# A change to a kernel

A Trainium2 kernel in Tile for eight cores. Each change is traced through the code before it is run; then its result is given, and at the end why.

## The inputs

From the reference program:

~~~python
kernel_name = 'mk_adaln_d1_jaxref_r8_dc369e'
~~~

The reference program's inputs, by name, type and shape, before any split over the cores:

~~~text
L0_attn_x: bfloat16 [16, 256, 128]
L0_attn_WQ_w: bfloat16 [128, 128]
L0_attn_WQ_b: bfloat16 [128]
L0_attn_WK_w: bfloat16 [128, 128]
L0_attn_WK_b: bfloat16 [128]
L0_attn_WV_w: bfloat16 [128, 128]
L0_attn_WV_b: bfloat16 [128]
L0_attn_Wo_w: bfloat16 [128, 128]
L0_attn_Wo_b: bfloat16 [128]
L0_ffn_router_w: bfloat16 [8, 128]
L0_ffn_w_fc: bfloat16 [8, 128, 512]
L0_ffn_b_fc: bfloat16 [8, 512]
L0_ffn_w_proj: bfloat16 [8, 512, 128]
L0_ffn_b_proj: bfloat16 [8, 128]
L0_c: bfloat16 [16, 128]
L0_wmod: bfloat16 [128, 768]
~~~

## The kernel

This version passes the check below.

~~~python
import numpy as np
from concourse import mybir
F32 = mybir.dt.float32
BF = mybir.dt.bfloat16
U32 = mybir.dt.uint32
I32 = mybir.dt.int32
AF = mybir.ActivationFunctionType
ALU = mybir.AluOpType
CORES = ("core_a", "core_b", "hbm")
def input_shard_spec():
    return {"L0_attn_x": (CORES, None, None), "L0_c": (CORES, None)}
def _consts():
    import ml_dtypes
    rmt = np.zeros((128, 128), np.float32)
    for e in range(128):
        h, d = divmod(e, 8)
        if d < 4:
            rmt[e, h * 8 + d + 4] = 1.0
        else:
            rmt[e, h * 8 + d - 4] = -1.0
    freq = 1.0 / 10000.0 ** (2.0 * np.arange(4, dtype=np.float32) / 8)
    ang = np.arange(256, dtype=np.float32)[:, None] * freq[None, :].astype(np.float32)
    cos, sin = np.cos(ang), np.sin(ang)
    d = np.arange(128) % 4
    bfc = np.concatenate([np.eye(128, dtype=np.float32), rmt, cos.T[d], sin.T[d]], 1).astype(ml_dtypes.bfloat16)
    head_in_tile = (np.arange(128) % 32) // 8
    hm = (head_in_tile[:, None] == np.arange(4)[None, :]).astype(np.float32)
    iota8 = np.tile(np.arange(8, dtype=np.float32)[None, :], (128, 2))
    f = np.concatenate([hm, iota8], 1).astype(np.float32)
    return np.ascontiguousarray(bfc), np.ascontiguousarray(f)
def kernel(tc, ins, outs):
    nc = tc.nc
    cb_np, cf_np = _consts()
    cb_d = nc.inline_tensor(cb_np, name="constb")
    cf_d = nc.inline_tensor(cf_np, name="constf")
    COUNT = int(np.float32(65536.0).view(np.int32))
    SPLIT = (0, 1, 2, 3)
    JOINT = (4, 5, 6, 7)
    with (
        tc.sbuf_pool(name="c", bufs=1) as cp,
        tc.sbuf_pool(name="w", bufs=2) as wp,
        tc.psum_pool(name="pm", bufs=1) as pm,
        tc.psum_pool(name="po", bufs=1) as po,
        tc.manual_schedule(),
    ):
        bqk2 = cp.tile([2, 128], BF, name="bqk2")
        nc.scalar.preload_act_table_set("natural_log_exp_and_others")
        epst = cp.tile([128, 1], F32, name="epst")
        nc.vector.memset(epst[:], 1e-5)
        x = cp.tile([128, 2, 2, 128], BF, name="x")
        xv = ins["L0_attn_x"].rearrange("b (p i) c -> p b (i c)", i=2)
        xd = x[:].rearrange("p b i c -> p b (i c)")
        xn = cp.tile([128, 2, 2, 128], BF, name="xn")
        xnv = ins["L0_attn_x"].rearrange("b (i p) c -> b p i c", p=128)
        ct = cp.tile([2, 128], BF, name="ct")
        cbt = cp.tile([128, 768], BF, name="cbt")
        wmod = cp.tile([128, 768], BF, name="wmod")
        wqk = cp.tile([128, 2, 128], BF, name="wqk")
        bvo2 = cp.tile([2, 128], BF, name="bvo2")
        cft = cp.tile([128, 20], F32, name="cft")
        wv = cp.tile([128, 128], BF, name="wv")
        wo = cp.tile([128, 128], BF, name="wo")
        rw = cp.tile([8, 128], BF, name="rw")
        bfr = cp.tile([32, 128], BF, name="bfr")
        bpj = cp.tile([8, 128], BF, name="bpj")
        wfc = cp.tile([128, 8, 512], BF, name="wfc")
        wpj = cp.tile([128, 8, 4, 128], BF, name="wpj")
        nc.gpsimd.dma_start(out=wmod[:], in_=ins["L0_wmod"][:, :])
        nc.sync.dma_start(out=ct[:], in_=ins["L0_c"][:, :])
        nc.sync.dma_start(out=xn[:, 0], in_=xnv[0])
        nc.sync.dma_start(out=cbt[:], in_=cb_d[:])
        nc.sync.dma_start(out=wqk[:, 1, :], in_=ins["L0_attn_WK_w"][:, :])
        nc.sync.dma_start(out=wqk[:, 0, :], in_=ins["L0_attn_WQ_w"][:, :])
        nc.sync.dma_start(out=xn[:, 1], in_=xnv[1])
        nc.sync.dma_start(out=cft[:], in_=cf_d[:])
        nc.sync.dma_start(out=wv[:], in_=ins["L0_attn_WV_w"][:, :])
        nc.sync.dma_start(out=wo[:], in_=ins["L0_attn_Wo_w"][:, :])
        for i, n in enumerate(("V", "o")):
            nc.sync.dma_start(out=bvo2[i : i + 1, :], in_=ins[f"L0_attn_W{n}_b"][:].unsqueeze(0))
        nc.sync.dma_start(out=xd, in_=xv)
        nc.sync.dma_start(out=rw[:], in_=ins["L0_ffn_router_w"][:, :])
        nc.sync.dma_start(out=bfr[:], in_=ins["L0_ffn_b_fc"].rearrange("e (k p) -> (e k) p", p=128))
        nc.sync.dma_start(out=bpj[:], in_=ins["L0_ffn_b_proj"][:, :])
        for h in range(2):
            nc.sync.dma_start(out=wfc[:, 4 * h : 4 * h + 4, :], in_=ins["L0_ffn_w_fc"][4 * h : 4 * h + 4].rearrange("e c h -> c e h"))
            nc.sync.dma_start(
                out=wpj[:, 4 * h : 4 * h + 4, :, :],
                in_=ins["L0_ffn_w_proj"][4 * h : 4 * h + 4].rearrange("e (k p) c -> p e k c", p=128),
            )
        rmt = cbt[:, 128:256]
        cosT = cbt[:, 256:512]
        sinT = cbt[:, 512:768]
        hm = cft[:, 0:4]
        iota8 = cft[:, 4:12]
        ones = cp.tile([128, 128], BF, name="ones")
        nc.vector.memset(ones[:], 1.0)
        idt = cp.tile([128, 128], BF, name="idt")
        nc.gpsimd.affine_select(
            out=idt[:], in_=ones[:], pattern=[[1, 128]], base=0, channel_multiplier=-1, compare_op=ALU.is_equal, fill=0.0
        )
        ident = idt[:]
        for i, n in enumerate(("Q", "K")):
            nc.gpsimd.dma_start(out=bqk2[i : i + 1, :], in_=ins[f"L0_attn_W{n}_b"][:].unsqueeze(0))
        zero = cp.tile([128, 288], BF, name="zero")
        vaug = cp.tile([128, 4, 16, 9], BF, name="vaug")
        nc.vector.memset(zero[:], 0.0)
        nc.vector.memset(zero[:].rearrange("p (a d) -> p a d", d=9)[:, :, 8:9], 1e-35)
        nc.vector.memset(vaug[:], 1.0)
        def layernorm(src, z, on_act):
            st = wp.tile([128, 2, 6], F32, name="st")
            mv = wp.tile([128, 2, 2], F32, name="mv")
            y = wp.tile([128, 2], F32, name="lny")
            v = wp.tile([128, 2], F32, name="lnv")
            t = wp.tile([128, 2], F32, name="lnt")
            for i in range(2):
                nc.vector.bn_stats(out=st[:, i, :], in_=src[:, i, :])
            yield
            for i in range(2):
                nc.vector.bn_aggr(out=mv[:, i, :], in_=st[:, i, :])
            if on_act:
                yield
                nc.scalar.activation(y[:], mv[:, :, 1], AF.Ln, bias=epst[:])
                nc.scalar.activation(y[:], y[:], AF.Exp, scale=-0.5)
                yield
            else:
                nc.vector.tensor_scalar(out=v[:], in0=mv[:, :, 1], scalar1=1e-5, scalar2=None, op0=ALU.add)
                yield
                nc.vector.tensor_scalar(
                    out=y[:].bitcast(I32), in0=v[:].bitcast(I32), scalar1=-0.5, scalar2=float(0x5F3759DF), op0=ALU.mult, op1=ALU.add
                )
                yield
            for _ in range(0 if on_act else 2):
                nc.vector.tensor_tensor(out=t[:], in0=y[:], in1=y[:], op=ALU.mult)
                yield
                nc.vector.scalar_tensor_tensor(out=t[:], in0=t[:], scalar=-0.5, in1=v[:], op0=ALU.mult, op1=ALU.mult)
                yield
                nc.vector.scalar_tensor_tensor(out=y[:], in0=t[:], scalar=1.5, in1=y[:], op0=ALU.add, op1=ALU.mult)
                yield
            for i in range(2):
                nc.vector.tensor_scalar(
                    out=z[:, i, :], in0=src[:, i, :], scalar1=mv[:, i, 0:1], scalar2=y[:, i : i + 1], op0=ALU.subtract, op1=ALU.mult
                )
        def run(g, n=None):
            k = 0
            for _ in g:
                k += 1
                if k == n:
                    return
        pp_ctx = tc.psum_pool(name="pp", bufs=1)
        pp = pp_ctx.__enter__()
        def stats(src):
            st = wp.tile([128, 2, 6], F32, name="st")
            mv = wp.tile([128, 2, 2], F32, name="mv")
            y = wp.tile([128, 2], F32, name="lny")
            for i in range(2):
                nc.vector.bn_stats(out=st[:, i, :], in_=src[:, i, :])
            yield mv, y
            for i in range(2):
                nc.vector.bn_aggr(out=mv[:, i, :], in_=st[:, i, :])
            yield
            nc.scalar.activation(y[:], mv[:, :, 1], AF.Ln, bias=epst[:])
            nc.scalar.activation(y[:], y[:], AF.Exp, scale=-0.5)
            yield
        def normalize(src, z, i, mv, y):
            nc.vector.tensor_scalar(
                out=z[:, i, :], in0=src[:, i, :], scalar1=mv[:, i, 0:1], scalar2=y[:, i : i + 1], op0=ALU.subtract, op1=ALU.mult
            )
        z0 = wp.tile([128, 2, 128], BF, name="z")
        z1 = wp.tile([128, 2, 128], BF, name="z")
        sg = cp.tile([128, 4, 2], F32, name="sg")
        sil = cp.tile([128, 2, 2], F32, name="sil")
        sp = cp.tile([128, 3, 2], BF, name="sp")
        mod = cp.tile([128, 6, 2], F32, name="mod")
        mod1 = cp.tile([128, 2, 2], F32, name="mod1")
        wqkT = cp.tile([128, 2, 256], BF, name="wqkT")
        bcol = cp.tile([128, 4], BF, name="bcol")
        bqk = cp.tile([128, 4], F32, name="bqk")
        hT = cp.tile([128, 2, 256], BF, name="hT")
        qm = cp.tile([128, 2, 4, 256], BF, name="qm")
        kT = cp.tile([128, 2, 256], BF, name="kT")
        wvT = cp.tile([128, 128], BF, name="wvT")
        rwT = cp.tile([128, 8], BF, name="rwT")
        bfc = cp.tile([128, 32], F32, name="bfc")
        pz = [pp.tile([128, 128], BF, name=f"pz{i}") for i in range(2)]
        pqk = pp.tile([128, 2, 256], F32, name="pqk", tag="QK")
        pmod = pp.tile([128, 2, 2], F32, name="pmod", tag="MK")
        pmod2 = po.tile([128, 4, 2], F32, name="pm2", tag="M")
        pk = [pp.tile([128, 256], F32, name="pk0")]
        pq = [pp.tile([128, 256], F32, name="pq0")]
        cos0 = cp.tile([128, 256], BF, name="cos0")
        sin0 = cp.tile([128, 256], BF, name="sin0")
        nc.gpsimd.tensor_scalar(out=cos0[:], in0=cosT, scalar1=hm[:, 0:1], scalar2=None, op0=ALU.mult)
        nc.gpsimd.tensor_scalar(out=sin0[:], in0=sinT, scalar1=hm[:, 0:1], scalar2=None, op0=ALU.mult)
        def modmm(js):
            for j in js:
                nt = 2 if j < 2 else 3
                for t in range(nt):
                    nc.tensor.matmul((pmod[:, j, :] if j < 2 else pmod2[:, j - 2, :]), lhsT=wmod[:, j * 128 : (j + 1) * 128], rhs=sp[:, t, :], start=(t == 0), stop=(t == nt - 1))
        pt = pm.tile([128, 2], BF, name="pA", tag="A")
        nc.tensor.transpose(pt[:], ct[:], ident[0:2, 0:2])
        nc.vector.tensor_scalar(out=sg[:, 0, :], in0=pt[:], scalar1=-1.0, scalar2=80.0, op0=ALU.mult, op1=ALU.min)
        nc.scalar.activation(sg[:, 1, :], sg[:, 0, :], AF.Exp)
        nc.vector.tensor_scalar(out=sg[:, 2, :], in0=sg[:, 1, :], scalar1=1.0, scalar2=None, op0=ALU.add)
        g0 = stats(xn[:, 0])
        nc.vector.reciprocal(sg[:, 3, :], sg[:, 2, :])
        s0 = next(g0)
        nc.vector.tensor_tensor(out=sil[:, 0, :], in0=sg[:, 3, :], in1=pt[:], op=ALU.mult)
        next(g0)
        next(g0)
        nc.vector.tensor_copy(sp[:, 0, :], sil[:, 0, :])
        nc.vector.tensor_tensor(out=sil[:, 1, :], in0=sil[:, 0, :], in1=sp[:, 0, :], op=ALU.subtract)
        nc.vector.tensor_copy(sp[:, 1, :], sil[:, 1, :])
        nc.vector.tensor_tensor(out=sp[:, 2, :], in0=sil[:, 1, :], in1=sp[:, 1, :], op=ALU.subtract)
        for i in range(2):
            normalize(xn[:, 0], z0, i, *s0)
        modmm((1, 0))
        for w in (1, 0):
            nc.tensor.matmul(pqk[:, w, :], lhsT=wqk[:, w, :], rhs=cbt[:, 0:256], start=True, stop=True)
        for i in range(2):
            nc.tensor.transpose(pz[i][:], z0[:, i, :], ident)
        pbc = pm.tile([128, 2], BF, name="pA", tag="A")
        nc.tensor.transpose(pbc[:], bqk2[:], ident[0:2, 0:2])
        modmm((2, 5, 3, 4))
        nc.vector.tensor_copy(mod[:, 0:2, :], pmod[:])
        nc.vector.tensor_scalar(out=mod1[:, 0, :], in0=pmod[:, 1, :], scalar1=1.0, scalar2=None, op0=ALU.add)
        nc.scalar.copy(wqkT[:, 1, :], pqk[:, 1, :])
        nc.vector.tensor_scalar(out=hT[:, 0, 0:128], in0=pz[0][:], scalar1=mod1[:, 0, 0:1], scalar2=mod[:, 0, 0:1], op0=ALU.mult, op1=ALU.add)
        nc.scalar.activation(hT[:, 0, 128:256], pz[1][:], AF.Identity, scale=mod1[:, 0, 0:1], bias=mod[:, 0, 0:1])
        nc.vector.tensor_copy(bcol[:, 0:2], pbc[:])
        nc.scalar.copy(wqkT[:, 0, :], pqk[:, 0, :])
        pbr = pm.tile([128, 8], F32, name="pA", tag="A")
        nc.tensor.matmul(pbr[:, 0:2], lhsT=ident, rhs=bcol[:, 0:2], start=True, stop=True)
        nc.tensor.matmul(pbr[:, 2:4], lhsT=rmt, rhs=bcol[:, 0:2], start=True, stop=True)
        g1 = stats(xn[:, 1])
        s1 = next(g1)
        nc.vector.tensor_copy(bqk[:], pbr[:, 0:4])
        nc.vector.tensor_copy(mod[:, 2:6, :], pmod2[:])
        gsg = cp.tile([128, 2, 2], F32, name="gsg")
        gv = cp.tile([128, 3, 2], F32, name="gv")
        dg = cp.tile([128, 6, 128], BF, name="dg")
        bvf = cp.tile([128, 2], F32, name="bvf")
        graw = mod[:].rearrange("p (a b) t -> p a b t", b=3)[:, :, 2, :]
        nc.gpsimd.tensor_scalar(out=gsg[:], in0=graw, scalar1=0.0, scalar2=2.0, op0=ALU.is_ge, op1=ALU.mult)
        nc.gpsimd.tensor_scalar(out=gsg[:], in0=gsg[:], scalar1=-1.0, scalar2=None, op0=ALU.add)
        next(g1)
        pk.append(pp.tile([128, 256], F32, name="pk1", tag="MK"))
        for r in range(2):
            nc.tensor.matmul(pk[r][:], lhsT=wqkT[:, 1, 128 * r : 128 * r + 128], rhs=hT[:, 0, :], start=True, stop=True)
        pq.append(pp.tile([128, 256], F32, name="pq1", tag="QK"))
        for r in range(2):
            nc.tensor.matmul(pq[r][:], lhsT=wqkT[:, 0, 128 * r : 128 * r + 128], rhs=hT[:, 0, :], start=True, stop=True)
        pwv = pm.tile([128, 170], BF, name="pA", tag="A")
        nc.tensor.transpose(pwv[:, 0:128], wv[:], ident)
        nc.tensor.transpose(pwv[:, 128:130], bvo2[:], ident[0:2, 0:2])
        nc.tensor.transpose(pwv[:, 130:138], rw[:], ident[0:8, 0:8])
        nc.tensor.transpose(pwv[:, 138:170], bfr[:], ident[0:32, 0:32])
        t1 = wp.tile([128, 256], BF, name="t1")
        t2 = wp.tile([128, 256], BF, name="t2")
        nc.vector.scalar_tensor_tensor(out=t1[:], in0=pk[0][:], scalar=bqk[:, 1:2], in1=cosT, op0=ALU.add, op1=ALU.mult)
        nc.vector.scalar_tensor_tensor(out=t2[:], in0=pk[1][:], scalar=bqk[:, 3:4], in1=sinT, op0=ALU.add, op1=ALU.mult)
        nc.gpsimd.tensor_tensor(out=kT[:, 0, :], in0=t1[:], in1=t2[:], op=ALU.add)
        nc.gpsimd.tensor_tensor(out=gv[:, 0:2, :], in0=graw, in1=gsg[:], op=ALU.mult)
        nc.gpsimd.tensor_scalar(out=gv[:, 0:2, :], in0=gv[:, 0:2, :], scalar1=0.25, scalar2=None, op0=ALU.max)
        nc.gpsimd.tensor_tensor(out=gv[:, 0:2, :], in0=gv[:, 0:2, :], in1=gsg[:], op=ALU.mult)
        q2 = wp.tile([128, 2, 256], BF, name="q2")
        u1 = wp.tile([128, 256], BF, name="u1")
        u2 = wp.tile([128, 256], BF, name="u2")
        nc.vector.scalar_tensor_tensor(out=u1[:], in0=pq[0][:], scalar=bqk[:, 0:1], in1=cos0[:], op0=ALU.add, op1=ALU.mult)
        nc.scalar.activation(q2[:, 1, :], pq[1][:], AF.Identity, bias=bqk[:, 2:3])
        nc.scalar.copy(wvT[:], pwv[:, 0:128])
        nc.scalar.activation(q2[:, 0, :], pq[0][:], AF.Identity, bias=bqk[:, 0:1])
        nc.scalar.copy(bvf[:], pwv[:, 128:130])
        nc.scalar.copy(rwT[:], pwv[:, 130:138])
        nc.scalar.copy(bfc[:], pwv[:, 138:170])
        nc.gpsimd.tensor_tensor(out=gv[:, 2, :], in0=gv[:, 0, :], in1=bvf[:, 1:2].broadcast_to([128, 2]), op=ALU.mult)
        nc.gpsimd.affine_select(
            out=dg[:], in_=gv[:].rearrange("p a b -> p (a b)").unsqueeze(2).broadcast_to([128, 6, 128]), pattern=[[0, 6], [1, 128]],
            base=0, channel_multiplier=-1, compare_op=ALU.is_equal, fill=0.0,
        )
        next(g1)
        pv = po.tile([128, 2, 128], F32, name="pA", tag="M")
        for i in range(2):
            nc.tensor.matmul(pv[:, i, :], lhsT=hT[:, 0, 128 * i : 128 * i + 128], rhs=wvT[:], start=True, stop=True)
        t1 = wp.tile([128, 256], BF, name="t1")
        t2 = wp.tile([128, 256], BF, name="t2")
        t3 = wp.tile([128, 256], BF, name="t3")
        nc.vector.tensor_tensor(out=u2[:], in0=q2[:, 1, :], in1=sin0[:], op=ALU.mult)
        nc.vector.tensor_tensor(out=qm[:, 0, 0, :], in0=u1[:], in1=u2[:], op=ALU.add)
        nc.vector.tensor_tensor(out=t1[:], in0=q2[:, 0, :], in1=cosT, op=ALU.mult)
        nc.vector.tensor_tensor(out=t2[:], in0=q2[:, 1, :], in1=sinT, op=ALU.mult)
        nc.vector.tensor_tensor(out=t3[:], in0=t1[:], in1=t2[:], op=ALU.add)
        def qmask(b, t, i):
            nc.vector.tensor_scalar(out=qm[:, b, i, :], in0=t[:], scalar1=hm[:, i : i + 1], scalar2=None, op0=ALU.mult)
        for i in range(2):
            normalize(xn[:, 1], z1, i, *s1)
        qmask(0, t3, 1)
        nc.vector.tensor_copy(vaug[:, 0:2, :, 0:8], pv[:].rearrange("p i (h d) -> p i h d", d=8))
        pp_ctx.__exit__(None, None, None)
        pb_ctx = tc.psum_pool(name="pb", bufs=3)
        pb = pb_ctx.__enter__()
        woT = cp.tile([128, 2, 128], BF, name="woT")
        xb = cp.tile([128, 2, 2, 128], F32, name="xb")
        gbB = cp.tile([128, 2, 128], F32, name="gbB")
        def pre1_h():
            p = pm.tile([128, 2, 128], BF, name="pA", tag="A")
            for i in range(2):
                nc.tensor.transpose(p[:, i, :], z1[:, i, :], ident)
            nc.vector.tensor_scalar(
                out=hT[:, 1, :].rearrange("c (i p) -> c i p", i=2), in0=p[:], scalar1=mod1[:, 0, 1:2], scalar2=mod[:, 0, 1:2],
                op0=ALU.mult, op1=ALU.add,
            )
        t4 = cp.tile([128, 256], BF, name="t4")
        def pre1_qk():
            pk = pm.tile([128, 2, 256], F32, name="pA", tag="A")
            ps = pb.tile([128, 2, 256], F32, name="s", tag="S")
            t = [wp.tile([128, 256], BF, name=f"t1{k}") for k in range(4)]
            for w, p in ((1, pk), (0, ps)):
                for r in range(2):
                    nc.tensor.matmul(p[:, r, :], lhsT=wqkT[:, w, 128 * r : 128 * r + 128], rhs=hT[:, 1, :], start=True, stop=True)
                for r, tab in enumerate((cosT, sinT)):
                    nc.vector.scalar_tensor_tensor(
                        out=t[2 * w + r][:], in0=p[:, r, :], scalar=bqk[:, 2 * r + w : 2 * r + w + 1], in1=tab, op0=ALU.add, op1=ALU.mult
                    )
            nc.vector.tensor_tensor(out=t4[:], in0=t[0][:], in1=t[1][:], op=ALU.add)
            nc.vector.tensor_tensor(out=kT[:, 1, :], in0=t[2][:], in1=t[3][:], op=ALU.add)
            qmask(1, t4, 0)
        def pre1_v():
            pv = pm.tile([128, 2, 128], F32, name="pA", tag="A")
            for i in range(2):
                nc.tensor.matmul(pv[:, i, :], lhsT=hT[:, 1, 128 * i : 128 * i + 128], rhs=wvT[:], start=True, stop=True)
            nc.vector.tensor_copy(vaug[:, 2:4, :, 0:8], pv[:].rearrange("p i (h d) -> p i h d", d=8))
        def prep_wo():
            p = pm.tile([128, 4, 128], F32, name="pA", tag="A")
            nc.tensor.matmul(p[:, 0:2, :], lhsT=wo[:], rhs=dg[:, 0:2, :], start=True, stop=True)
            nc.tensor.matmul(p[:, 2:4, :], lhsT=ones[:], rhs=dg[:, 4:6, :], start=True, stop=True)
            nc.vector.tensor_copy(woT[:], p[:, 0:2, :])
            for b in range(2):
                nc.vector.tensor_tensor(out=xb[:, b], in0=p[:, 2 + b, :].unsqueeze(1).broadcast_to([128, 2, 128]), in1=x[:, b], op=ALU.add)
            nc.vector.tensor_scalar(out=mod1[:, 1, :], in0=mod[:, 4, :], scalar1=1.0, scalar2=None, op0=ALU.add)
        def prep_gb():
            p = po.tile([128, 2, 128], F32, name="pg", tag="M")
            nc.tensor.matmul(p[:], lhsT=ones[:], rhs=dg[:, 2:4, :], start=True, stop=True)
            nc.vector.tensor_copy(gbB[:], p[:])
        x1 = cp.tile([128, 4, 128], F32, name="x1")
        rcs = cp.tile([128, 2, 2, 16], F32, name="rcs")
        okb = cp.tile([128, 64], BF, name="okb")
        flag = cp.tile([1, 1], F32, name="flag")
        mine0 = cp.tile([128, 258], BF, name="mine0")
        nc.gpsimd.memset(mine0[:, 256:258], 0.0)
        def judge_a():
            ok = wp.tile([128, 64], F32, name="ok")
            r = rcs[:].rearrange("p a b c -> p (a b c)")
            nc.gpsimd.tensor_scalar(out=ok[:], in0=r, scalar1=1e25, scalar2=None, op0=ALU.is_le)
            nc.gpsimd.tensor_scalar(out=okb[:], in0=r, scalar1=1e-33, scalar2=None, op0=ALU.is_ge)
            nc.gpsimd.tensor_tensor(out=okb[:], in0=okb[:], in1=ok[:], op=ALU.mult)
        def judge_b():
            okc = wp.tile([128, 1], F32, name="okc")
            nc.vector.tensor_reduce(out=okc[:], in_=okb[:], axis=mybir.AxisListType.X, op=ALU.add)
            nc.gpsimd.tensor_copy(mine0[:, 256:257], okc[:])
        def attention_max(b):
            o = cp.tile([128, 2, 16, 9], F32, name=f"osb{b}")
            for h in range(16):
                j, i = h // 4, h % 4
                rows = slice(32 * j, 32 * j + 32)
                ps = pm.tile([128, 2, 256], F32, name="pA", tag="A")
                for qt in range(2):
                    nc.tensor.matmul(
                        ps[:, qt, :], lhsT=qm[rows, b, i, 128 * qt : 128 * qt + 128], rhs=kT[rows, b, :], start=True, stop=True
                    )
                sm = wp.tile([128, 2, 256], F32, name="sm")
                dn = wp.tile([128, 2, 256], F32, name="dn")
                mx = wp.tile([128, 2], F32, name="mx")
                pe = wp.tile([128, 2, 256], BF, name="pe")
                nc.vector.tensor_scalar(out=sm[:], in0=ps[:], scalar1=SC, scalar2=None, op0=ALU.mult)
                nc.gpsimd.affine_select(
                    out=sm[:], in_=sm[:], pattern=[[128, 2], [-1, 256]], base=0, channel_multiplier=1, compare_op=ALU.is_ge, fill=-1e30
                )
                nc.vector.tensor_reduce(out=mx[:], in_=sm[:], axis=mybir.AxisListType.X, op=ALU.max)
                nc.vector.tensor_tensor(out=sm[:], in0=sm[:], in1=mx[:].unsqueeze(2).broadcast_to([128, 2, 256]), op=ALU.subtract)
                nc.scalar.activation(sm[:], sm[:], AF.Tanh, scale=0.5)
                nc.vector.tensor_scalar(out=dn[:], in0=sm[:], scalar1=-1.0, scalar2=1.0, op0=ALU.mult, op1=ALU.add)
                nc.vector.reciprocal(dn[:], dn[:])
                nc.vector.scalar_tensor_tensor(out=pe[:], in0=sm[:], scalar=1.0, in1=dn[:], op0=ALU.add, op1=ALU.mult)
                pt_ = po.tile([128, 2, 2, 128], BF, name="pA", tag="M")
                for qt in range(2):
                    for kt in range(2):
                        nc.tensor.transpose(pt_[:, qt, kt, :], pe[:, qt, 128 * kt : 128 * kt + 128], ident)
                pT = wp.tile([128, 2, 2, 128], BF, name="pTm")
                nc.vector.tensor_copy(pT[:], pt_[:])
                y = po.tile([128, 2, 9], F32, name="pA", tag="M")
                for qt in range(2):
                    for kt in range(2):
                        nc.tensor.matmul(
                            y[:, qt, :], lhsT=pT[:, qt, kt, :], rhs=vaug[:, 2 * b + kt, h, :], start=(kt == 0), stop=(kt == 1)
                        )
                nc.vector.tensor_copy(o[:, :, h, :], y[:])
            return o
        h2T = cp.tile([128, 4, 128], BF, name="h2T")
        comb = cp.tile([128, 4, 8], F32, name="comb")
        acc = cp.tile([128, 4, 128], F32, name="acc")
        def mid(b, o, on_act=False):
            bs = slice(2 * b, 2 * b + 2)
            rc = rcs[:, b]
            nc.vector.reciprocal(rc, o[:, :, :, 8])
            yield
            on = wp.tile([128, 2, 16, 8], BF, name="on")
            nc.vector.tensor_tensor(
                out=on[:], in0=o[:, :, :, 0:8], in1=rc.unsqueeze(3).broadcast_to([128, 2, 16, 8]), op=ALU.mult,
            )
            yield
            p = po.tile([128, 2, 128], BF, name="pA", tag="M")
            for i in range(2):
                nc.tensor.transpose(p[:, i, :], on[:, i].rearrange("p h d -> p (h d)"), ident)
            oT = wp.tile([128, 256], BF, name="oT")
            nc.vector.tensor_scalar(
                out=oT[:].rearrange("p (i q) -> p i q", i=2), in0=p[:], scalar1=bvf[:, 0:1], scalar2=None, op0=ALU.add
            )
            yield
            py = po.tile([128, 2, 128], F32, name="pA", tag="M")
            for i in range(2):
                nc.tensor.matmul(py[:, i, :], lhsT=oT[:, i:256:2], rhs=woT[:, b, :], start=True, stop=True)
            x1b = x1[:, bs, :]
            nc.vector.tensor_tensor(out=x1b, in0=py[:], in1=xb[:, b], op=ALU.add)
            z = wp.tile([128, 2, 128], BF, name="z")
            for _ in layernorm(x1b, z, on_act):
                yield
            yield
            p = po.tile([128, 2, 128], BF, name="pA", tag="M")
            for i in range(2):
                nc.tensor.transpose(p[:, i, :], z[:, i, :], ident)
            yield
            nc.vector.tensor_scalar(
                out=h2T[:, bs, :], in0=p[:], scalar1=mod1[:, 1, b : b + 1], scalar2=mod[:, 3, b : b + 1], op0=ALU.mult, op1=ALU.add
            )
            yield
        def route(b, ppool=None, ptag="A"):
            bs = slice(2 * b, 2 * b + 2)
            pl = (ppool or pm).tile([128, 2, 8], F32, name="pA", tag=ptag)
            for i in range(2):
                nc.tensor.matmul(pl[:, i, :], lhsT=h2T[:, 2 * b + i, :], rhs=rwT[:], start=True, stop=True)
            m8 = wp.tile([128, 2, 8], F32, name="m8")
            ix = wp.tile([128, 2, 8], U32, name="ix")
            ixf = wp.tile([128, 2, 8], F32, name="ixf")
            gg = wp.tile([128, 2, 2], F32, name="gg")
            df = wp.tile([128, 2, 2], F32, name="df")
            lg = wp.tile([128, 2, 8], F32, name="lg")
            tg = wp.tile([128, 2, 2], F32, name="tg")
            c2 = wp.tile([128, 2, 2, 8], F32, name="c2")
            cbb = wp.tile([128, 2, 8], BF, name="cbb")
            nc.vector.tensor_copy(lg[:], pl[:])
            yield
            for i in range(2):
                nc.vector.max(m8[:, i, :], lg[:, i, :])
            yield
            nc.vector.tensor_tensor(out=df[:, :, 0], in0=m8[:, :, 0], in1=m8[:, :, 1], op=ALU.subtract)
            nc.vector.tensor_tensor(out=df[:, :, 1], in0=m8[:, :, 1], in1=m8[:, :, 0], op=ALU.subtract)
            yield
            for i in range(2):
                nc.vector.max_index(ix[:, i, :], m8[:, i, :], lg[:, i, :])
            yield
            nc.vector.tensor_copy(ixf[:], ix[:])
            yield
            nc.vector.tensor_tensor(
                out=c2[:], in0=iota8.unsqueeze(1).unsqueeze(1).broadcast_to([128, 2, 2, 8]),
                in1=ixf[:, :, 0:2].unsqueeze(3).broadcast_to([128, 2, 2, 8]), op=ALU.is_equal,
            )
            yield
            nc.scalar.activation(tg[:], df[:], AF.Tanh, scale=0.5)
            yield
            nc.vector.tensor_scalar(out=gg[:], in0=tg[:], scalar1=0.5, scalar2=0.5, op0=ALU.mult, op1=ALU.add)
            yield
            nc.vector.tensor_tensor(out=c2[:], in0=c2[:], in1=gg[:].unsqueeze(3).broadcast_to([128, 2, 2, 8]), op=ALU.mult)
            yield
            nc.vector.tensor_tensor(out=comb[:, bs, :], in0=c2[:, :, 0, :], in1=c2[:, :, 1, :], op=ALU.add)
            nc.gpsimd.tensor_copy(cbb[:], comb[:, bs, :])
            yield
            pc = pm.tile([8, 2, 128], BF, name="pA", tag="A")
            for i in range(2):
                nc.tensor.transpose(pc[:, i, :], cbb[:, i, :], ident)
            cT8 = wp.tile([8, 2, 128], BF, name="cT8")
            nc.vector.tensor_copy(cT8[:], pc[:])
            yield
            pa = pm.tile([128, 2, 128], F32, name="pA", tag="A")
            for i in range(2):
                nc.tensor.matmul(pa[:, i, :], lhsT=cT8[:, i, :], rhs=bpj[:], start=True, stop=True)
            nc.vector.tensor_copy(acc[:, bs, :], pa[:])
        SC = 1.0 / np.sqrt(8.0).item()
        os_ = {}
        pts = {}
        def scores(g, filler=None):
            b, i = g // 4, g % 4
            s = [pb.tile([128, 2, 512], F32, name="s", tag="S") for _ in range(2)]
            for jp in range(2):
                if jp and filler:
                    filler()
                for j in (2 * jp, 2 * jp + 1):
                    rows = slice(32 * j, 32 * j + 32)
                    nc.tensor.matmul(
                        s[jp][:, j % 2, 0:384].rearrange("p (g q) -> p g q", q=128)[:, 0:3:2, :], lhsT=kT[rows, b, 0:128],
                        rhs=qm[rows, b, i, :].rearrange("p (g q) -> p g q", q=128), start=True, stop=False,
                    )
                for j in (2 * jp, 2 * jp + 1):
                    rows = slice(32 * j, 32 * j + 32)
                    nc.tensor.matmul(s[jp][:, j % 2, 128:256], lhsT=kT[rows, b, 128:256], rhs=qm[rows, b, i, 128:256], start=False, stop=True)
            return s
        def softmax(n, s):
            pT = wp.tile([128, 2, 3, 128], BF, name="pT", bufs=6)
            nc.scalar.activation(pT[:], s[:, :, 0:384].rearrange("p j (g q) -> p j g q", q=128), AF.Exp, scale=SC)
            nc.gpsimd.affine_select(
                out=pT[:, :, 0:2, :], in_=pT[:, :, 0:2, :], pattern=[[0, 2], [0, 2], [1, 128]], base=0, channel_multiplier=-1,
                compare_op=ALU.is_ge, fill=0.0,
            )
            pts[n] = pT
        def pv_mm(n):
            b, i, jp = n // 8, (n % 8) // 2, n % 2
            if n % 8 == 0:
                os_[b] = (po if b == 0 else pm).tile([128, 2, 16, 9], F32, name="o", tag="M" if b == 0 else "A")
                nc.tensor.matmul(
                    os_[b][:].rearrange("p i h d -> p (i h d)"), lhsT=ones[:], rhs=zero[:], start=True, stop=False, skip_group_check=True
                )
            o, pT = os_[b], pts.pop(n)
            for jj in range(2):
                h = 4 * (2 * jp + jj) + i
                for qt, g, kt in ((1, 2, 0), (0, 0, 0), (1, 1, 1)):
                    nc.tensor.matmul(
                        o[:, qt, h, :], lhsT=pT[:, jj, g, :], rhs=vaug[:, 2 * b + kt, h, :], start=False, stop=(g == 1), skip_group_check=True
                    )
        def step(g):
            next(g, None)
        s_next = scores(0)
        pre1_h()
        qmask(0, t3, 2)
        qmask(0, t3, 3)
        m0 = None
        for g in range(8):
            s_cur = s_next
            softmax(2 * g, s_cur[0])
            if g == 7:
                run(m0, 1)
            softmax(2 * g + 1, s_cur[1])
            if g == 7:
                nc.scalar.preload_act_table_set("gelu_apprx_tanh_and_others")
            if g + 1 < 8:
                s_next = scores(g + 1, {3: prep_wo, 6: lambda: run(m0, 2)}.get(g))
            if g == 0:
                pre1_qk()
                continue
            if g == 1:
                pv_mm(0)
            if g == 5:
                run(m0, 1)
            if g:
                pv_mm(2 * g - 1)
            if g == 4:
                m0 = mid(0, os_[0], on_act=True)
                run(m0, 2)
            elif g == 7:
                run(m0, 3)
            pv_mm(2 * g)
            if g == 1:
                pre1_v()
                for i in range(1, 4):
                    qmask(1, t4, i)
        pb_ctx.__exit__(None, None, None)
        pf_ctx = tc.psum_pool(name="pf", bufs=4)
        pb = pf_ctx.__enter__()
        py_ctx = tc.psum_pool(name="py", bufs=2)
        pyp = py_ctx.__enter__()
        units = [(e, 0, 2) for e in SPLIT] + [(e, 0, 4) for e in JOINT] + [(e, 2, 2) for e in SPLIT]
        def fc(u, q, f=None):
            e, t0, nt = units[u]
            n = nt * 128
            per = 512 // n
            rhs = h2T[:, t0 : t0 + nt, :].rearrange("c t p -> c (t p)")
            if f is None:
                f = pb.tile([128, per, n], F32, name="f", tag="S")
            for k in range(per):
                kk = per * q + k
                nc.tensor.matmul(f[:, k, :], lhsT=wfc[:, e, 128 * kk : 128 * kk + 128], rhs=rhs, start=True, stop=True)
            return f
        def banks(u):
            return units[u][2]
        gs_ = {}
        def gelu(u, q, f):
            e, t0, nt = units[u]
            n = nt * 128
            per = 512 // n
            if q == 0:
                gs_[u] = wp.tile([128, 4, n], BF, name=f"g{nt}", bufs=3)
            for k in range(per):
                kk = per * q + k
                nc.scalar.activation(gs_[u][:, kk, :], f[:, k, :], AF.Gelu_apprx_tanh, bias=bfc[:, 4 * e + kk : 4 * e + kk + 1])
        LAST = {len(SPLIT) + len(JOINT) - 1: 0, len(units) - 1: 1}
        wg = cp.tile([128, 2, 4, 128], BF, name="wg")
        accx = cp.tile([128, 4, 128], F32, name="accx")
        def gate_weights(b):
            e = units[[u for u in LAST if LAST[u] == b][0]][0]
            nc.gpsimd.tensor_tensor(
                out=wg[:, b], in0=wpj[:, e], in1=gbB[:, b, :].unsqueeze(1).broadcast_to([128, 4, 128]), op=ALU.mult
            )
        def proj(u):
            e, t0, nt = units[u]
            g = gs_.pop(u)
            ys = []
            for t in range(t0, t0 + nt, 2):
                py = (pyp if t == t0 else po).tile([128, 2, 128], F32, name="y", tag="Y" if t == t0 else "M")
                gated = LAST.get(u) == t // 2
                for i in range(2):
                    j = t - t0 + i
                    for k in range(4):
                        nc.tensor.matmul(
                            py[:, i, :], lhsT=g[:, k, 128 * j : 128 * j + 128], rhs=wg[:, t // 2, k, :] if gated else wpj[:, e, k, :],
                            start=(k == 0), stop=(k == 3),
                        )
                ys.append((t, gated, py))
            return ys
        def gate_acc(b):
            bs = slice(2 * b, 2 * b + 2)
            nc.vector.tensor_tensor(
                out=accx[:, bs, :], in0=acc[:, bs, :], in1=gbB[:, b, :].unsqueeze(1).broadcast_to([128, 2, 128]), op=ALU.mult
            )
            nc.vector.tensor_tensor(out=accx[:, bs, :], in0=accx[:, bs, :], in1=x1[:, bs, :], op=ALU.add)
        def combine(u, ys):
            e = units[u][0]
            for t0, gated, py in ys:
                for i in range(2):
                    t = t0 + i
                    nc.vector.scalar_tensor_tensor(
                        out=mines[t // 2][:, 128 * i : 128 * i + 128] if gated else acc[:, t, :], in0=py[:, i, :],
                        scalar=comb[:, t, e : e + 1], in1=(accx if gated else acc)[:, t, :], op0=ALU.mult, op1=ALU.add,
                    )
                if gated:
                    everys[t0 // 2] = send(t0 // 2, mines[t0 // 2], t0 // 2)
        mines = [mine0, cp.tile([128, 256], BF, name="mine1")]
        everys = {}
        pid = nc.sync.partition_id()
        ov = outs[0].rearrange("(r b) (p i) c -> b p r (i c)", r=8, i=2)
        def send(b, mine, tag):
            bs = slice(2 * b, 2 * b + 2)
            n = mine.shape[1]
            every = cp.tile([128, 8, n], BF, name=f"every{tag}")
            with tc.collective(replica_groups=[list(range(8))], shared_outs=[every[:]], sems=1) as cc:
                (recv,) = cc.sems
                inc = cc.remote_dma_broadcast_einops(every[:], mine[:], remote_sem=recv, repeat="R p f -> S p R f")
                cc.wait_inc(recv, inc, acquire=[every[:]])
            with tc.If(pid == 0):
                nc.sync.dma_start(out=ov[b], in_=every[:, :, 0:256])
            return every
        def redo():
            for b in range(2):
                o = attention_max(b)
                for g in (mid(b, o), route(b)):
                    run(g)
                bs = slice(2 * b, 2 * b + 2)
                for e in range(8):
                    g = wp.tile([128, 4, 256], BF, name="g2", bufs=3)
                    for q in range(2):
                        f = pm.tile([128, 2, 256], F32, name="pA", tag="A")
                        for k in range(2):
                            kk = 2 * q + k
                            nc.tensor.matmul(
                                f[:, k, :], lhsT=wfc[:, e, 128 * kk : 128 * kk + 128], rhs=h2T[:, bs, :].rearrange("c t p -> c (t p)"),
                                start=True, stop=True,
                            )
                            nc.scalar.activation(g[:, kk, :], f[:, k, :], AF.Gelu_apprx_tanh, bias=bfc[:, 4 * e + kk : 4 * e + kk + 1])
                    y = po.tile([128, 2, 128], F32, name="pA", tag="M")
                    for i in range(2):
                        for k in range(4):
                            nc.tensor.matmul(
                                y[:, i, :], lhsT=g[:, k, 128 * i : 128 * i + 128], rhs=wpj[:, e, k, :], start=(k == 0), stop=(k == 3)
                            )
                    for i in range(2):
                        t = 2 * b + i
                        nc.vector.scalar_tensor_tensor(
                            out=acc[:, t, :], in0=y[:, i, :], scalar=comb[:, t, e : e + 1], in1=acc[:, t, :], op0=ALU.mult, op1=ALU.add
                        )
                mine = cp.tile([128, 256], BF, name=f"mine{2 + b}")
                gate_acc(b)
                nc.vector.tensor_copy(mine[:].rearrange("p (i c) -> p i c", i=2), accx[:, bs, :])
                send(b, mine, 2 + b)
        flow = [(u, q) for u in range(len(units)) for q in range(banks(u))]
        nsp = 2 * len(SPLIT)
        fs = {}
        def act(k):
            gelu(*flow[k], fs.pop(k))
        def pre(k):
            if k < len(flow):
                fs[k] = fc(*flow[k])
        run(m0)
        pv_mm(15)
        pre(0)
        m1 = mid(1, os_[1])
        run(m1, 1)
        r0 = route(0, pyp, "Y")
        run(m1, 1)
        step(r0)
        pre(1)
        judge_a()
        run(r0, 2)
        run(m1, 1)
        pre(2)
        run(r0, 2)
        run(m1, 1)
        pre(3)
        act(0)
        pre(4)
        step(r0)
        act(1)
        pre(5)
        for n in range(9):
            if n == 1:
                step(r0)
            if n in (3, 5, 7):
                step(r0)
            run(m1, 1)
        act(2)
        py0 = proj(0)
        pre(6)
        act(3)
        pre(7)
        run(r0, 1)
        run(m1, 1)
        run(m1)
        act(4)
        run(r0)
        pre(8)
        act(5)
        r1 = route(1, po, "M")
        step(r1)
        pre(9)
        py1 = proj(1)
        act(6)
        pre(10)
        combine(0, py0)
        act(7)
        pre(11)
        run(r1, 2)
        py2 = proj(2)
        combine(1, py1)
        run(r1, 3)
        act(8)
        pre(12)
        py3 = proj(3)
        combine(2, py2)
        act(9)
        pre(13)
        act(10)
        step(r1)
        run(r1, 3)
        pre(14)
        prep_gb()
        act(11)
        pre(15)
        act(12)
        pre(16)
        run(r1, 1)
        combine(3, py3)
        act(13)
        pre(17)
        run(r1)
        judge_b()
        gate_weights(0)
        gate_weights(1)
        combine(4, proj(4))
        for k in range(14, len(flow)):
            u, q = flow[k]
            act(k)
            pre(k + 4)
            if q == banks(u) - 1:
                combine(u, proj(u))
                if u + 1 in LAST:
                    gate_acc(LAST[u + 1])
        p = pm.tile([1, 8], F32, name="pA", tag="A")
        nc.tensor.matmul(p[:], lhsT=ones[:, 0:1], rhs=everys[0][:, :, 256], start=True, stop=True)
        nc.vector.tensor_reduce(out=flag[:], in_=p[:], axis=mybir.AxisListType.X, op=ALU.add)
        ok = nc.values_load(flag[:].bitcast(I32))
        with tc.If(ok != COUNT, preferred_fallthrough_block=False):
            redo()
        py_ctx.__exit__(None, None, None)
        pf_ctx.__exit__(None, None, None)
~~~

## The check

Each version is built for the chip and then run in the instruction-level simulator with its race detector on. The run must end, and the outputs must be finite and agree with the reference within bounds. A version can fail by a data race, a semaphore race, a deadlock, NaN or inf, wrong values, a read of memory that it has not written, or a refusal by the build. The simulator fills memory that was never written with NaN and refuses most reads of bytes that still belong to an earlier tile. Tile gives a tile its slot at its first write; tiles of one tag take their slots in the order in which the code first writes them, while other ready work may be reordered; a deadlock over slots is found when the kernel is built.

## Change 1, to the kernel above

~~~diff
--- before.py
+++ after.py
@@ -106,36 +106,17 @@
         nc.vector.memset(zero[:], 0.0)
         nc.vector.memset(zero[:].rearrange("p (a d) -> p a d", d=9)[:, :, 8:9], 1e-35)
         nc.vector.memset(vaug[:], 1.0)
-        def layernorm(src, z, on_act):
+        def layernorm(src, z):
             st = wp.tile([128, 2, 6], F32, name="st")
             mv = wp.tile([128, 2, 2], F32, name="mv")
             y = wp.tile([128, 2], F32, name="lny")
-            v = wp.tile([128, 2], F32, name="lnv")
-            t = wp.tile([128, 2], F32, name="lnt")
             for i in range(2):
                 nc.vector.bn_stats(out=st[:, i, :], in_=src[:, i, :])
             yield
             for i in range(2):
                 nc.vector.bn_aggr(out=mv[:, i, :], in_=st[:, i, :])
-            if on_act:
-                yield
-                nc.scalar.activation(y[:], mv[:, :, 1], AF.Ln, bias=epst[:])
-                nc.scalar.activation(y[:], y[:], AF.Exp, scale=-0.5)
-                yield
-            else:
-                nc.vector.tensor_scalar(out=v[:], in0=mv[:, :, 1], scalar1=1e-5, scalar2=None, op0=ALU.add)
-                yield
-                nc.vector.tensor_scalar(
-                    out=y[:].bitcast(I32), in0=v[:].bitcast(I32), scalar1=-0.5, scalar2=float(0x5F3759DF), op0=ALU.mult, op1=ALU.add
-                )
-                yield
-            for _ in range(0 if on_act else 2):
-                nc.vector.tensor_tensor(out=t[:], in0=y[:], in1=y[:], op=ALU.mult)
-                yield
-                nc.vector.scalar_tensor_tensor(out=t[:], in0=t[:], scalar=-0.5, in1=v[:], op0=ALU.mult, op1=ALU.mult)
-                yield
-                nc.vector.scalar_tensor_tensor(out=y[:], in0=t[:], scalar=1.5, in1=y[:], op0=ALU.add, op1=ALU.mult)
-                yield
+            nc.gpsimd.tensor_scalar(out=y[:], in0=mv[:, :, 1], scalar1=1e-5, scalar2=-0.5, op0=ALU.add, op1=ALU.pow)
+            yield
             for i in range(2):
                 nc.vector.tensor_scalar(
                     out=z[:, i, :], in0=src[:, i, :], scalar1=mv[:, i, 0:1], scalar2=y[:, i : i + 1], op0=ALU.subtract, op1=ALU.mult
@@ -398,7 +379,7 @@
         h2T = cp.tile([128, 4, 128], BF, name="h2T")
         comb = cp.tile([128, 4, 8], F32, name="comb")
         acc = cp.tile([128, 4, 128], F32, name="acc")
-        def mid(b, o, on_act=False):
+        def mid(b, o):
             bs = slice(2 * b, 2 * b + 2)
             rc = rcs[:, b]
             nc.vector.reciprocal(rc, o[:, :, :, 8])
@@ -422,7 +403,7 @@
             x1b = x1[:, bs, :]
             nc.vector.tensor_tensor(out=x1b, in0=py[:], in1=xb[:, b], op=ALU.add)
             z = wp.tile([128, 2, 128], BF, name="z")
-            for _ in layernorm(x1b, z, on_act):
+            for _ in layernorm(x1b, z):
                 yield
             yield
             p = po.tile([128, 2, 128], BF, name="pA", tag="M")
@@ -535,8 +516,6 @@
         for g in range(8):
             s_cur = s_next
             softmax(2 * g, s_cur[0])
-            if g == 7:
-                run(m0, 1)
             softmax(2 * g + 1, s_cur[1])
             if g == 7:
                 nc.scalar.preload_act_table_set("gelu_apprx_tanh_and_others")
@@ -552,7 +531,7 @@
             if g:
                 pv_mm(2 * g - 1)
             if g == 4:
-                m0 = mid(0, os_[0], on_act=True)
+                m0 = mid(0, os_[0])
                 run(m0, 2)
             elif g == 7:
                 run(m0, 3)
@@ -707,12 +686,12 @@
         step(r0)
         act(1)
         pre(5)
-        for n in range(9):
-            if n == 1:
-                step(r0)
-            if n in (3, 5, 7):
-                step(r0)
-            run(m1, 1)
+        run(m1, 1)
+        step(r0)
+        step(r0)
+        run(m1, 1)
+        step(r0)
+        step(r0)
         act(2)
         py0 = proj(0)
         pre(6)
~~~

### Trace

1. The diff, hunk by hunk.
 - `layernorm` loses its `on_act` argument, the `lnv` and `lnt` tiles, the ScalarE Ln/Exp branch, and the VectorE bit-trick with its two Newton rounds. It gains one `nc.gpsimd.tensor_scalar` from `mv[:, :, 1]` to `y`, with ops add and pow. Buffers: `wp` tags `mv` and `lny`.
 - `mid` loses `on_act`, and its call becomes `layernorm(x1b, z)`.
 - In the attention loop the `run(m0, 1)` between the two `softmax` calls of `g == 7` goes.
 - `m0 = mid(0, os_[0])` drops the keyword.
 - The nine-trip loop over `m1` and `r0` becomes two `run(m1, 1)` and four `step(r0)`.
 - No semaphore, PSUM tag or shape changes directly. The generator positions do.

2. Does a caller still pass the removed argument? `layernorm` is called only in `mid`. `mid` is called as `mid(0, os_[0])`, `mid(1, os_[1])` and, in `redo`, `mid(b, o)`. All three match the new signature. `stats` is separate and still uses `epst`, so that tile keeps its readers.

3. Yields of the new `mid`:
 - 1 after `rc`, 2 after `on`, 3 after `oT`.
 - Then `py`, `x1b` and `bn_stats`, with 4.
 - Then `bn_aggr` and pow, with 5.
 - Then both normalizing `tensor_scalar` into `z`, with 6.
 - Then the transposes, with 7, and `h2T`, with 8.

 The old `on_act` path had one more yield between aggregation and Ln/Exp's end (9 in all). The old VectorE path had 9 inside `layernorm`, hence 15 in all.

4. Does `m0` still reach `h2T` before its readers?
 - `g == 4` runs 2, to yield 2. `g == 5` runs 1, to yield 3.
 - The filler of `scores(7)` at `g == 6` runs 2, to yield 5, so `y` is written there.
 - At `g == 7`, `run(m0, 3)` goes through yields 6, 7 and 8, so `h2T[:, 0:2, :]` is written. The later `run(m0)` only ends the generator.
 - Old count: 2, 3, 5, then the removed 1 to 6, then 3 to 9, the same final place.

 The first reader, `pre(0)`, comes after `run(m0)`. Closed by the count 8.

5. Does `m1` still line up?
 - Before the replaced loop it has run 1, 1, 1, 1, so it stands at yield 4 (`bn_stats` done).
 - Old: nine more, to 13, the yield after normalization. New: two more, to 6, the yield after normalization.
 - Later `run(m1, 1)` does the transposes (7), and `run(m1)` writes `h2T[:, 2:4, :]` and ends.

 The readers `route(1, po, "M")` and units with `t0 + nt = 4` come afterwards; the first joint unit is flow index 8, and `pre(8)` follows `run(m1)`. The order holds.

6. Does `r0` keep its count? Before the loop: `step` 1, `run` 2, `run` 2, `step` 1, giving yield 6 (`c2` equality). The old loop stepped at n = 1, 3, 5, 7; four steps reach yield 10 (`comb` and `cbb`). The new text has four steps as well: tanh 7, `gg` 8, product 9, `comb` 10. Then `run(r0, 1)` builds `cT8`, and `run(r0)` writes `acc[:, 0:2, :]`, ahead of `combine(0, py0)`. A lost step would have left `acc` unwritten; none is lost.

7. Could the PSUM tags swap their order? On `po` tag `M`, `m1` first writes its `p` and `py` before yield 4, and the transposes' `p` after `proj(0)`. `proj(0)` uses `pyp` only, since unit 0 has `nt` 2. `r0` uses `pm` tag `A` at yield 10 to 11. The sequence of first writes per tag is as before, since the moved span (yields 4 to 6) allocates no PSUM.

8. SBUF slots. `lny` has two slots. Writers in order: `g0`, `g1`, `m0`, `m1`, then two in `redo`. The write for `m0` follows the reads by `normalize(xn[:, 0], ...)`; that for `m1` follows `normalize(xn[:, 1], ...)`. `z` turns over the same way. Removing `lnv` and `lnt` only frees space.

9. Is the new operand legal on GpSimd? The input `mv[:, :, 1]` is fp32 SBUF, [128, 2], step 2 elements (8 bytes). The output `y` is fp32 SBUF [128, 2]. No PSUM operand, which the Trainium skill's GPSIMD page forbids. Scalars are immediates. Whether that engine takes pow is not stated by the Trainium skill; the kernel uses two-op `tensor_scalar` with arithmetic there already (`is_ge`, `mult`), and nothing printed refuses pow. This stays a residual doubt.

10. Ordering across engines. `bn_aggr` on VectorE writes `mv`, the pow reads it on Pool, and VectorE reads `y` as a pointer scalar. Tile tracks these tile accesses and places the waits; they lie outside any critical section. Each core reads only partitions it owns, and its producer is VectorE, so the GpSimd-to-GpSimd stale read of the skill does not arise.

11. Can the Pool queue stall in a circle? At `g == 6` the pow is traced inside `scores(7)`, behind the `affine_select` of softmax 12 and 13 and ahead of those of 14 and 15. It needs `bn_aggr`, which needs `py`, whose matmuls precede it on TensorE. For its PSUM slots `scores(7)` waits at most for the exponentials of 11 and 12, issued earlier. Every edge points backwards in program order. For `m1` the pow precedes the `cbb` copy, and its producer chain again is earlier.

12. Values. The result is (var + 1e-5) to the power -0.5, the same quantity that Ln/Exp or Newton gave. Variance is not negative, so the base is at least about 1e-5 and the result at most about 316: no NaN. With Ln and its Exp gone, the only later activations before the gelu preload are softmax Exp, in the set loaded at the start.

13. Weighing. The schedule counts agree at every consumer, tag order is unchanged, and the dependencies are plain tile accesses. The riskiest new access is Pool's pow into `y`, read as `scalar2=y[:, i : i + 1]`; it is written before yield 5 and read after it, with a tracked dependency. The remaining doubt is builder acceptance of pow on that engine. A pass is forecast.

Verdict before the run: it passes the check (chance of passing: 87 in 100).

### Result

The version was refused by the build.

~~~text
AssertionError: tensor_scalar on nc.gpsimd: op0=add and op1=pow must each be one of bypass, add, subtract, mult, max, min, is_equal, is_gt, is_ge, is_le, is_lt, the Pool engine's TENSOR_SCALAR op set (neuron-cc: NCC_IXCG966 "Instruction engine check failed (Pool)"; a bit-vector op pair is a Vector-engine-only form there, NCC_IBIR766). not_equal and the bit-vector ops run on nc.vector.tensor_scalar; divide, pow, mod and abs_max on neither engine's tensor_scalar
~~~

## Trying a fix

The builder checks both ops of `tensor_scalar` on `nc.gpsimd` against a fixed list. The new line in `layernorm` gives `op0=ALU.add`, which is listed, and `op1=ALU.pow`, which is not. The message adds that pow runs on neither engine's `tensor_scalar`, so moving the line to VectorE would not cure it. Step 9 left the op as a doubt, but judged that nothing refused it. No other printed line uses pow. A repair has to supply (var + 1e-5) to the power -0.5 from accepted ops inside the same yield span. VectorE can form `v` and the bit-trick seed exactly as the passing kernel did. Pool can then run two Newton rounds with mult and add only. This keeps one path without `on_act`, Pool's share of the work, the ScalarE branch removed and the shorter schedule. Ln/Exp for `m1` would follow the gelu preload.

~~~diff
--- before.py
+++ after.py
@@ -116,5 +116,15 @@
             for i in range(2):
                 nc.vector.bn_aggr(out=mv[:, i, :], in_=st[:, i, :])
-            nc.gpsimd.tensor_scalar(out=y[:], in0=mv[:, :, 1], scalar1=1e-5, scalar2=-0.5, op0=ALU.add, op1=ALU.pow)
+            v = wp.tile([128, 2], F32, name="lnv")
+            t = wp.tile([128, 2], F32, name="lnt")
+            nc.vector.tensor_scalar(out=v[:], in0=mv[:, :, 1], scalar1=1e-5, scalar2=None, op0=ALU.add)
+            nc.vector.tensor_scalar(
+                out=y[:].bitcast(I32), in0=v[:].bitcast(I32), scalar1=-0.5, scalar2=float(0x5F3759DF), op0=ALU.mult, op1=ALU.add
+            )
+            for _ in range(2):
+                nc.gpsimd.tensor_tensor(out=t[:], in0=y[:], in1=y[:], op=ALU.mult)
+                nc.gpsimd.tensor_tensor(out=t[:], in0=t[:], in1=v[:], op=ALU.mult)
+                nc.gpsimd.tensor_scalar(out=t[:], in0=t[:], scalar1=-0.5, scalar2=1.5, op0=ALU.mult, op1=ALU.add)
+                nc.gpsimd.tensor_tensor(out=y[:], in0=y[:], in1=t[:], op=ALU.mult)
             yield
             for i in range(2):
~~~

Every Pool op is now mult or add, both on the message's list, on fp32 SBUF tiles. The integer seed stays on VectorE, where the passing kernel ran it. No yield moves, so `mid` still has 8. `lnv` and `lnt` return at their old size, and their dependencies point backwards. Batch 0 now gets the Newton result instead of Ln/Exp, and a small rounding difference could move a close routing choice. That and a fault hidden behind the refusal are the remaining risks. Chance of passing: 90 in 100.

The patched version passed the check.

The run confirms that the builder accepts the VectorE seed with the eight mult and add instructions on Pool, and that batch 0 stays within bounds on the Newton result; the patched version was not run on a chip. The patch cures the fault for the check. It gives up the single Pool instruction and brings back `lnv`, `lnt` and the integer seed. The shorter schedule stays. No other printed line needs mending.

## Why change 1 failed

What decides is the op set of one instruction form on one engine, a builder rule that the message itself states. Both ops of a fused pair must be in the set, so one accepted op does not carry the other. Before the change `layernorm` took its inverse square root either from ScalarE's Ln and Exp or from VectorE's bit trick with Newton rounds, so no line asked for a power.

On a chip. The build refuses this version, so no program exists and nothing reaches a chip.

The trace in hindsight. Step 9 is where the trace fell short. It wrote "nothing printed refuses pow. This stays a residual doubt", and let the legality of `is_ge` with `mult` on Pool stand for a different op. Step 13 then forecast a pass over that open doubt.

The printed code gave a warning rather than the list: every other `nc.gpsimd.tensor_scalar` uses only mult, is_ge, is_le, add or max, no other instruction uses `ALU.pow`, and the VectorE branch that the change removed built an inverse square root without it. The patched version goes back to that arithmetic, with the rounds on Pool.

The yield counts in steps 3 to 6 recount correctly.

Step 6 is wrong in one remark, that a lost step would have left `acc` unwritten: `run(r0)` has no count and exhausts the generator. A lost step would only have moved that work later, still ahead of `combine(0, py0)`.

To carry over. When a change puts an ALU op into an instruction form and engine where the passing kernel never uses it, check that op against the engine's set for that form; if the set is unknown, build the value from ops that the kernel already uses there, as the patched version did with mult and add on Pool.
